# A change to a kernel

A Trainium2 kernel in raw Bass. Each change is traced through the code before it is run; then its result is given, and at the end why.

## The inputs

From the reference program:

~~~python
kernel_name = 'mk_xattn_seq_d2_seqx_r4_d86a6b'
~~~

The reference program's inputs, by name, type and shape:

~~~text
x: float32 [16, 512, 256]
ctx_1024: float32 [16, 64, 256]
itok_BxS_0_255: int32 [16, 512]
L0_xattn_gamma_q: float32 [256]
L0_xattn_gamma_kv: float32 [256]
L0_xattn_Wq: float32 [256, 256]
L0_xattn_Wk: float32 [256, 256]
L0_xattn_Wv: float32 [256, 256]
L0_xattn_Wo: float32 [256, 256]
L1_xattn_Wq: float32 [256, 256]
L1_xattn_bq: float32 [256]
L1_xattn_Wk: float32 [256, 256]
L1_xattn_bk: float32 [256]
L1_xattn_Wv: float32 [256, 256]
L1_xattn_bv: float32 [256]
L1_xattn_Wf: float32 [256, 256]
L1_xattn_bf: float32 [256]
L1_xattn_ln_gamma: float32 [256]
L1_xattn_ln_beta: float32 [256]
~~~

## The kernel

This version passes the check below. Parts that the changes do not touch are left out, as marked.

~~~python
import concourse.bass as bass
from concourse import mybir
from contextlib import ExitStack
B, T, D, K, H = 16, 512, 256, 64, 16
HD = D // H
# ... lines 6 to 19 stand in the diff
    f32r = mybir.dt.float32r
    i32 = mybir.dt.int32
    ALU = mybir.AluOpType
    ACT = mybir.ActivationFunctionType
    AX = mybir.AxisListType
    es = ExitStack()
    with es:
        def sb(name, shape, dt=f32):
            return es.enter_context(nc.sbuf_tensor(name, shape, dt))
        def sem(name):
# ... lines 30 to 72 stand in the diff
        xp_lo = sb("xp_lo", [P, DC, T], f32r)
        smax = sb("smax", [P, TT])
        sdiff = sb("sdiff", [P, TT, K])
        ex = sb("ex", [P, TT, K])
        ssum = sb("ssum", [P, TT])
        rsum = sb("rsum", [P, TT])
        enf = sb("enf", [P, TT, K])
        en = sb("en", [P, TT, 2, K], f32r)
        eT = sb("eT", [P, T], f32r)
        stats = sb("stats", [P, TT, 6])
        mean_gap, nmean2, m2_sum, gap_sq, var = (sb(n, [P, TT]) for n in ("mean_gap", "nmean2", "m2_sum", "gap_sq", "var"))
        rstd = sb("rstd", [P, TT])
# ... lines 85 to 99 stand in the diff
        cmean = sb("cmean", [P, CT])
        crs = sb("crs", [P, CT])
        ps = es.enter_context(nc.psum_tensor("ps", [P, 8, 512], f32))
        consts_in, ctx_in, wk1_in, wv1_in, w0_in, w1_in, x_in, idx_in = map(sem, (
            "consts_in", "ctx_in", "wk1_in", "wv1_in", "w0_in", "w1_in", "x_in", "idx_in"))
        ctxT_in = [sem("ctxT_in0"), sem("ctxT_in1")]
# ... lines 106 to 122 stand in the diff
            "smax_ready", "sdiff_ready", "ex_ready", "ssum_ready", "rsum_ready", "enf_ready", "enh_ready", "en_ready"))
        eT_mm, eT_ready, z_mm = map(sem, ("eT_mm", "eT_ready", "z_mm"))
        stats_ready, parts_ready, gap_ready, var_ready, rstd_ready, nmean_ready, nbias_ready = map(sem, (
            "stats_ready", "parts_ready", "gap_ready", "var_ready", "rstd_ready", "nmean_ready", "nbias_ready"))
        zn_ready, zg_ready, zo_ready, out_done, last_zg, last_zo, last_out_done = map(sem, (
# ... lines 128 to 138 left out
        def steps_turned(engine, head, tail):
# ... lines 140 to 149 left out
            tail(None, B - 1)
            head(None, None, B - 1)
        def first(n):
            return isinstance(n, int) and n == 0
        def is_last(n):
# ... lines 155 to 162 stand in the diff
        def _(sp):
            def weight(name, src, done):
                sp.dma_start(raw[name], src.rearrange("(c p) e -> p c e", p=P)).then_inc(done, 16)
            def load(i):
                sp.dma_start(x_ring[:, i % RING, :, :], xT[i].rearrange("(c p) t -> p c t", p=P)).then_inc(x_in, 16)
                sp.dma_start(idx_ring[:, i % RING, :], idx[i].partition_broadcast(P)).then_inc(idx_in, 16)
            weight("k1", wk1, wk1_in)
            for n in range(2):
                rows = slice(n * 512, (n + 1) * 512)
# ... lines 172 to 182 left out
            weight("q1", wq1, w1_in)
            weight("f1", wf1, w1_in)
            for t, v in ((bf_row, bf1), (lng_row, ln_g), (lnb_row, ln_b)):
                sp.dma_start(t[:, :], v.partition_broadcast(P)).then_inc(w1_in, 16)
# ... lines 187 to 196 stand in the diff
                for odd in range(2):
                    sp.dma_start(vfd[half * K:(half + 1) * K, odd::2, :], vfn[odd * K:(odd + 1) * K, :, :]).then_inc(vfd_in, 16)
            for i in range(2, RING):
                sp.wait_ge(x_in, 16 * i)
                sp.wait_ge(idx_in, 16 * i)
# ... lines 202 to 208 stand in the diff
            for h in range(2):
                sp.wait_ge(last_zo, h + 1)
                sp.dma_start(out[B - 1, 2 * h * P:(2 * h + 2) * P, :].rearrange("(j p) d -> p j d", p=P),
                             zo[:, 2 * h:2 * h + 2, :]).then_inc(last_out_done, 16)
            sp.wait_ge(last_out_done, 16 * 2)
        @block.gpsimd
        def _(pool):
            G = nc.gpsimd
            G.memset(minus_half[:, :], -0.5).then_inc(half_set, 1)
            G.memset(zeros[:, :], 0.0).then_inc(half_set, 1)
            G.memset(k1T[:, :, B * K:], 0.0).then_inc(k1_padded, 1)
            pool.wait_ge(cms_done, CT)
            G.tensor_scalar(cmean[:, :], cms[:, :], 1.0 / D, EPS_RMS, ALU.mult, ALU.add).then_inc(cmean_done, 1)
# ... lines 222 to 248 stand in the diff
                    G.tensor_tensor(rstd[:, :], var[:, :], minus_half[:, 0:TT], ALU.pow).then_inc(rstd_ready, 1)
                    pool.wait_ge(rstd_ready, n + 1)
                    pool.wait_ge(nmean_ready, n + 1)
                    G.tensor_tensor(nbias[:, :], nmean[:, :], rstd[:, :], ALU.mult).then_inc(nbias_ready, 1)
                if f is not None and not last:
                    split_x_lo(f + 1)
                if n is not None and not is_last(n):
# ... lines 256 to 258 left out
                    G.tensor_tensor(zo, zn, lng_row[:, :].unsqueeze(1).broadcast_to([P, TT, D]), ALU.mult).then_inc(zg_ready, 1)
                    pool.wait_ge(zg_ready, n + 1)
                    G.tensor_tensor(zo, zo, lnb_row[:, :].unsqueeze(1).broadcast_to([P, TT, D]), ALU.add).then_inc(zo_ready, 1)
# ... lines 262 to 277 stand in the diff
        def _(pe):
            mm = nc.tensor.matmul
            def result(n, parts):
                if n >= 4:
                    owner = RESULTS[n - 4]
                    pe.wait_ge(prep_act if owner == "act" else prep_dve, copied_until(n - 4, owner))
                for i, (stationary, moving, cols) in enumerate(parts):
                    last = mm(ps[:, 4 + n % 4, 0:cols], stationary, moving, start=(i == 0), stop=(i == len(parts) - 1))
                last.then_inc(prep_mm, 1)
            def transposed(n0, name, src):
                for n in range(2):
                    if name == "k1":
                        pe.wait_ge(ctxT_in[n], 16)
                    for e in range(DC):
                        result(n0 + 2 * n + e, [(raw[name][:, c, e * P:(e + 1) * P], src[:, c, n * 512:(n + 1) * 512], 512)
                                                for c in range(DC)])
# ... lines 294 to 298 left out
            for t in range(CT):
# ... lines 300 to 302 left out
                for c in range(DC):
                    last = nc.tensor.transpose(ps[:, t % 4, c * P:(c + 1) * P], kn[:, t, c * P:(c + 1) * P], ident)
                last.then_inc(knT_mm, 1)
# ... lines 306 to 322 stand in the diff
                        last = mm(ps[:, 6 + t % 2, 0:D], v1T[:, c, t * P:(t + 1) * P], raw["f1"][:, c, :],
                                  start=(c == 0), stop=(c == DC - 1))
                    last.then_inc(vf_mm, 1)
            def product(o, hi, lo, m_hi, m_lo, start, stop, done=None):
                mm(o, hi, m_hi, start=start, stop=False)
                mm(o, lo, m_hi, start=False, stop=False)
                last = mm(o, hi, m_lo, start=False, stop=stop)
                if stop and done is not None:
                    last.then_inc(done, 1)
# ... lines 332 to 369 stand in the diff
                            pe.wait_ge(zn_ready, 2 * b + e - 1)
                        for c in range(DC):
                            if e == 0:
# ... lines 373 to 398 stand in the diff
                        for c in range(DC):
                            i = mm(ps[:, 7, j * P:(j + 1) * P], q1T[:, c, j * P:(j + 1) * P],
# ... lines 401 to 417 stand in the diff
                        mm(ps[:, 6 + j // 2, at:at + P], xpT[:, c, j * P:(j + 1) * P], ident,
                           is_transpose=True, start=(at == 0), stop=False, skip_group_check=True)
# ... lines 420 to 443 stand in the diff
                    back(3)
                    pe.wait_ge(vf_ready, b + 1)
                    for j in range(TT):
                        at = (j % 2) * D
                        for part in (vf_hi, vf_lo):
# ... lines 449 to 457 stand in the diff
            A = nc.scalar.activation
            act.wait_ge(consts_in, 16 * 2)
            act.wait_ge(ctx_in, 16)
            for t in range(CT):
# ... lines 462 to 464 left out
            def copy_out(n, dst, cols, func, **kw):
                act.wait_ge(prep_mm, n + 1)
                return A(dst, ps[:, 4 + n % 4, 0:cols], func, **kw)
            for n0, dst, bias in ((K1, k1T, 3), (V1, v1T, 4)):
                for h in range(2):
                    for e in range(DC):
                        copy_out(n0 + 2 * h + e, dst[:, e, h * 512:(h + 1) * 512], 512, ACT.Gelu,
                                 bias=vec[:, bias, e:e + 1]).then_inc(prep_act, 1)
            for t in range(CT):
                act.wait_ge(knT_mm, t + 1)
                A(knT[:, :, t * P:(t + 1) * P], ps[:, t % 4, 0:D].rearrange("p (c n) -> p c n", c=DC), ACT.Copy).then_inc(knT_cp, 1)
            def split_x_hi(f):
                act.wait_ge(x_in, 16 * f + 16)
# ... lines 478 to 508 stand in the diff
                    if not first(n):
                        act.wait_ge(zg_ready, n)
                    for j in range(TT):
                        i = A(zn[:, j, :], ps[:, 6 + j // 2, (j % 2) * D:(j % 2 + 1) * D], ACT.Identity,
# ... lines 513 to 544 stand in the diff
            V = nc.vector
            dve.wait_ge(consts_in, 16 * 2)
            dve.wait_ge(w0_in, 16 * 3)
            for n, g in (("k0", 1), ("v0", 1), ("q0", 0)):
                for c in range(DC):
                    last = V.tensor_scalar(raw[n][:, c, :], raw[n][:, c, :], vec[:, g, c:c + 1], None, ALU.mult)
                last.then_inc(folded, 1)
            dve.wait_ge(crs_done, 1)
            for t in range(CT):
                V.tensor_scalar(kn[:, t, :], ctx_sb[:, t, :], crs[:, t:t + 1], None, ALU.mult).then_inc(kn_done, 1)
            dve.wait_ge(w1_in, 16 * 6)
            dve.wait_ge(folded, 3)
            for i, n in enumerate(("q0", "o0", "q1")):
# ... lines 558 to 608 stand in the diff
                    V.scalar_tensor_tensor(nmean2[:, :], mean_e, -1.0, mean_o, ALU.mult, ALU.subtract)
                    V.scalar_tensor_tensor(m2_sum[:, :], m2_e, D * LN_EPS, m2_o, ALU.add, ALU.add).then_inc(parts_ready, 1)
                    dve.wait_ge(parts_ready, n + 1)
                    V.scalar_tensor_tensor(gap_sq[:, :], mean_gap[:, :], 0.25, mean_gap[:, :], ALU.mult, ALU.mult).then_inc(gap_ready, 1)
                    V.tensor_scalar(nmean[:, :], nmean2[:, :], 0.5, None, ALU.mult).then_inc(nmean_ready, 1)
# ... lines 614 to 632 stand in the diff
                    dve.wait_ge(sc_mm, b + 1)
                    sc = ps[:, 7, :].rearrange("p (j n) -> p j n", n=P)[:, :, 0:K]
                    def per_row(t):
                        return t[:, :].unsqueeze(2).broadcast_to([P, TT, K])
# ... lines 637 to 640 left out
                    V.tensor_reduce(ssum[:, :], ex[:, :, :], AX.X, ALU.add).then_inc(ssum_ready, 1)
                    dve.wait_ge(ssum_ready, b + 1)
                    V.reciprocal(rsum[:, :], ssum[:, :]).then_inc(rsum_ready, 1)
# ... lines 644 to 682 stand in the diff
                pair = slice(2 * h, 2 * h + 2)
                dve.wait_ge(zn_ready, 2 * (B - 1) + h + 1)
                if h == 0:
                    dve.wait_ge(out_done, 16 * (B - 1))
                V.tensor_tensor(zo[:, pair, :], zn[:, pair, :], lng_row[:, :].unsqueeze(1).broadcast_to([P, 2, D]), ALU.mult).then_inc(last_zg, 1)
                dve.wait_ge(last_zg, h + 1)
                V.tensor_tensor(zo[:, pair, :], zo[:, pair, :], lnb_row[:, :].unsqueeze(1).broadcast_to([P, 2, D]), ALU.add).then_inc(last_zo, 1)
def shape_constants():
    import numpy as np
# ... lines 692 to 705 stand in the diff
    import concourse.bacc as bacc
    from concourse.bass_utils import run_bass_kernel_spmd
    a = {k: np.asarray(v) for k, v in inputs.items()}
    ctx = a["ctx_1024"].reshape(B * K, D)
# ... lines 710 to 726 left out
~~~

## The check

Each version is built for the chip and then run in the instruction-level simulator with its race detector on. The run must end, and the outputs must be finite and agree with the reference within bounds. A version can fail by a data race, a semaphore race, a deadlock, NaN or inf, wrong values, a read of memory that it has not written, or a refusal by the build. The simulator fills memory that was never written with NaN and refuses most reads of bytes that still belong to an earlier tile.

## Change 1, to the kernel above

~~~diff
--- before.py
+++ after.py
@@ -6,14 +6,14 @@
 P = 128
 DC = D // P
 TT = T // P
-PAIRS = H // 2
+SHIFTS = 3
 HPH = H // DC
 EPS_RMS = 1.1920929e-07
 EPS_DEN = 1e-06
 LN_EPS = 1e-05
 CT = B * K // P
 RING = 4
-C_ID, C_HEAD, C_HALF, C_DEN, C_POS, C_EPS, C_END = 0, 128, 136, 138, 234, 236, 237
+C_ID, C_SEL, C_POS, C_EPS, C_END = 0, 128, 224, 227, 228
 def xattn_pair(nc: bass.Bass, xT, ctx, ctxT, idx, vectors, wq0T, wk0T, wv0T, wo0T,
                wq1, wk1, wv1, wf1, bf1, ln_g, ln_b, consts, out):
     f32 = mybir.dt.float32
@@ -30,43 +30,37 @@
             return es.enter_context(nc.semaphore(name))
         cst = sb("cst", [P, C_END])
         ident = cst[:, C_ID:C_ID + P]
-        head_mask = cst[:, C_HEAD:C_HEAD + HPH]
-        half_mask = cst[:, C_HALF:C_HALF + 2]
-        den_sel = cst[:, C_DEN:C_DEN + 96].rearrange("p (s c) -> p s c", s=3)
-        pos = cst[:, C_POS:C_POS + 1]
-        pos1 = cst[:, C_POS + 1:C_POS + 2]
+        sum_sel = cst[:, C_SEL:C_SEL + 96].rearrange("p (g c) -> p g c", g=3)
+        pos = [cst[:, C_POS + s:C_POS + s + 1] for s in range(SHIFTS)]
         den_eps = cst[:, C_EPS:C_EPS + 1]
         vec = sb("vec", [P, 5, DC])
         bf_row = sb("bf_row", [P, D])
         lng_row = sb("lng_row", [P, D])
         lnb_row = sb("lnb_row", [P, D])
         minus_half = sb("minus_half", [P, CT])
-        zeros = sb("zeros", [P, D])
+        zeros = sb("zeros", [P, 2 * D])
         x_ring = sb("x_ring", [P, RING, DC, T])
         idx_ring = sb("idx_ring", [P, RING, T], i32)
-        v0d = sb("v0d", [P, B, D])
+        kv0 = sb("kv0", [P, B, 2, D])
         vfd = sb("vfd", [P, B, D])
         k1T = sb("k1T", [P, DC, B * K + K])
         w_hi = {n: sb("wh_" + n, [P, DC, D], f32r) for n in ("q0", "o0", "q1")}
         w_lo = {n: sb("wl_" + n, [P, DC, D], f32r) for n in ("q0", "o0", "q1")}
-        k0_hi = sb("k0_hi", [P, DC, B * K], f32r)
-        k0_lo = sb("k0_lo", [P, DC, B * K], f32r)
-        kb_hi = sb("kb_hi", [P, DC, HPH * K], f32r)
-        kb_lo = sb("kb_lo", [P, DC, HPH * K], f32r)
-        vblk = sb("vblk", [P, PAIRS, 2 * HD])
+        kv = sb("kv", [P, 2, D], f32r)
+        onehot = sb("onehot", [P, SHIFTS, T], f32r)
         vf_hi = sb("vf_hi", [P, D], f32r)
         vf_lo = sb("vf_lo", [P, D], f32r)
-        above = sb("above", [P, T])
-        mask = sb("mask", [P, T])
         x_hi = sb("x_hi", [P, DC, T], f32r)
         x_lo = sb("x_lo", [P, DC, T], f32r)
-        q0_hi = sb("q0_hi", [P, DC, T], f32r)
-        q0_lo = sb("q0_lo", [P, DC, T], f32r)
-        w = sb("w", [P, PAIRS, T])
-        den_sb = sb("den_sb", [P, T])
-        dmin = sb("dmin", [P, TT])
+        qkp = sb("qkp", [P, 2 * SHIFTS, DC * T])
+        qk = qkp[:, 0:SHIFTS, :].rearrange("p s (c t) -> p s c t", c=DC)
+        att = qkp[:, SHIFTS:2 * SHIFTS, :].rearrange("p s (j d) -> p s j d", j=TT)
+        s_sb = sb("s_sb", [P, T])
+        w = sb("w", [P, SHIFTS, TT, H])
+        den = sb("den", [P, TT, H])
         dcl = sb("dcl", [P, TT, H])
         rden = sb("rden", [P, TT, H])
+        wn = sb("wn", [P, SHIFTS, TT, H])
         o_hi = sb("o_hi", [P, DC, T], f32r)
         o_lo = sb("o_lo", [P, DC, T], f32r)
         xp_hi = sb("xp_hi", [P, DC, T], f32r)
@@ -85,15 +79,18 @@
         nmean = sb("nmean", [P, TT])
         nbias = sb("nbias", [P, TT])
         bufs = sb("bufs", [P, 8, DC * T])
-        xsq, rep_sb, oT, _, xpT, q1T, _, _ = (bufs[:, n, :].rearrange("p (c t) -> p c t", c=DC) for n in range(8))
-        rexp, zn, zo = (bufs[:, n, :].rearrange("p (j d) -> p j d", j=TT) for n in (3, 6, 7))
-        ctx_sb = w[:, 0:4, :].rearrange("p a b -> p (a b)").rearrange("p (t d) -> p t d", d=D)
-        kn = w[:, 4:8, :].rearrange("p a b -> p (a b)").rearrange("p (t d) -> p t d", d=D)
+        xsq, _, _, q0, xpT, q1T, _, _ = (bufs[:, n, :].rearrange("p (c t) -> p c t", c=DC) for n in range(8))
+        zn, zo = (bufs[:, n, :].rearrange("p (j d) -> p j d", j=TT) for n in (6, 7))
+        def rows(t):
+            return t.rearrange("p a b -> p (a b)").rearrange("p (t d) -> p t d", d=D)
+        ctx_sb = rows(qkp[:, 0:2, :])
+        kn = rows(qkp[:, 2:4, :])
         knT = bufs[:, 0:2, :]
-        v0n = bufs[:, 2:4, :].rearrange("p a b -> p (a b)").rearrange("p (t d) -> p t d", d=D)
+        kv_hi = [[rows(t[:, :, :]) for t in pair] for pair in ((xp_hi, xp_lo), (o_hi, o_lo))]
+        kv_lo = [rows(qkp[:, 0:2, :]), rows(qkp[:, 4:6, :])]
         v1T = bufs[:, 4:6, :]
         ctxT_sb = bufs[:, 6:8, :]
-        vfn = bufs[:, 6:8, :].rearrange("p a b -> p (a b)").rearrange("p (t d) -> p t d", d=D)
+        vfn = rows(bufs[:, 6:8, :])
         raw = {n: vfd[:, 2 * i:2 * i + 2, :] for i, n in enumerate(("k0", "v0", "k1", "v1", "f1", "q0", "o0", "q1"))}
         csq = x_ring[:, RING - 1, 0, 0:D]
         cms = sb("cms", [P, CT])
@@ -106,17 +103,14 @@
         folded, weights_hi, weights_ready, cms_done, cmean_done, crs_done, kn_done, knT_mm, knT_cp, half_set, k1_padded = map(sem, (
             "folded", "weights_hi", "weights_ready", "cms_done", "cmean_done", "crs_done", "kn_done", "knT_mm", "knT_cp",
             "half_set", "k1_padded"))
-        prep_mm, prep_act, prep_dve, k0h_cp, v0d_in, vf_mm, vf_copied, vfd_in = map(sem, (
-            "prep_mm", "prep_act", "prep_dve", "k0h_cp", "v0d_in", "vf_mm", "vf_copied", "vfd_in"))
-        kblk_ready, vblk_ready, vfh_ready, vf_ready = map(sem, ("kblk_ready", "vblk_ready", "vfh_ready", "vf_ready"))
-        above_ready, mask_ready, xsq_ready, xh_ready, xl_ready = map(sem, (
-            "above_ready", "mask_ready", "xsq_ready", "xh_ready", "xl_ready"))
-        q0_mm, q0h_ready, q0l_ready, s_mm, relu_done, w_ready = map(sem, (
-            "q0_mm", "q0h_ready", "q0l_ready", "s_mm", "relu_done", "w_ready"))
-        den_mm, num_mm, den_cp, denT_mm, dmin_ready, dcl_ready, rden_ready = map(sem, (
-            "den_mm", "num_mm", "den_cp", "denT_mm", "dmin_ready", "dcl_ready", "rden_ready"))
-        rexp_ready, rep_mm, rep_cp, o_ready, oh_ready, ol_ready = map(sem, (
-            "rexp_ready", "rep_mm", "rep_cp", "o_ready", "oh_ready", "ol_ready"))
+        prep_mm, prep_act, prep_dve, kvh_cp, kv0_in, vf_mm, vf_copied, vfd_in = map(sem, (
+            "prep_mm", "prep_act", "prep_dve", "kvh_cp", "kv0_in", "vf_mm", "vf_copied", "vfd_in"))
+        kv_ready, vfh_ready, vf_ready = map(sem, ("kv_ready", "vfh_ready", "vf_ready"))
+        onehot_ready, xsq_ready, xh_ready, xl_ready = map(sem, ("onehot_ready", "xsq_ready", "xh_ready", "xl_ready"))
+        q0_mm, q0_cp, kg_mm, qk_ready, s_mm, s_cp, sT_mm, w_ready = map(sem, (
+            "q0_mm", "q0_cp", "kg_mm", "qk_ready", "s_mm", "s_cp", "sT_mm", "w_ready"))
+        den_ready, dcl_ready, rden_ready, wn_ready, vg_mm, att_ready, o_mm, oh_ready, ol_ready = map(sem, (
+            "den_ready", "dcl_ready", "rden_ready", "wn_ready", "vg_mm", "att_ready", "o_mm", "oh_ready", "ol_ready"))
         xp_mm, xp_ready, xph_ready, xpl_ready, q1_mm, q1_ready, sc_mm = map(sem, (
             "xp_mm", "xp_ready", "xph_ready", "xpl_ready", "q1_mm", "q1_ready", "sc_mm"))
         smax_ready, sdiff_ready, ex_ready, ssum_ready, rsum_ready, enf_ready, enh_ready, en_ready = map(sem, (
@@ -155,8 +149,8 @@
             return isinstance(n, int) and n == B - 1
         def f32_view(t):
             return t.bitcast(f32)
-        RESULTS = ["act"] * 4 + ["act"] * 4 + ["act"] * CT + ["dve"] * 4
-        K1, V1, V0, K0 = 0, 4, 8, 8 + CT
+        RESULTS = ["act"] * 4 + ["act"] * 4 + ["dve"] * (2 * CT)
+        K1, V1, KV = 0, 4, 8
         def copied_until(n, engine):
             return sum(e == engine for e in RESULTS[:n + 1])
         @block.sync
@@ -187,10 +181,13 @@
             sp.wait_ge(x_in, 16)
             sp.wait_ge(idx_in, 16)
             load(1)
-            sp.wait_ge(prep_act, copied_until(V0 + CT - 1, "act"))
-            for half in range(2):
-                for odd in range(2):
-                    sp.dma_start(v0d[half * K:(half + 1) * K, odd::2, :], v0n[odd * K:(odd + 1) * K, :, :]).then_inc(v0d_in, 16)
+            sp.wait_ge(prep_dve, 2 * CT)
+            for odd in range(2):
+                half = slice(odd * K, (odd + 1) * K)
+                for m in range(2):
+                    for t in range(2):
+                        sp.dma_start(kv0[0:K, 8 * t + odd:8 * t + 8:2, m, :], f32_view(kv_hi[m][t][half, :, :])).then_inc(kv0_in, 16)
+                    sp.dma_start(kv0[K:P, odd::2, m, :], kv_lo[m][half, :, :]).then_inc(kv0_in, 16)
             sp.wait_ge(vf_copied, CT)
             sp.wait_ge(weights_ready, 3)
             for half in range(2):
@@ -202,7 +199,7 @@
                 load(i)
             with sp.Fori(1, B - RING + 1) as read:
                 sp.wait_ge(xp_ready, 2 * read)
-                sp.wait_ge(mask_ready, read)
+                sp.wait_ge(onehot_ready, read)
                 sp.wait_ge(x_in, 16 * read + 16 * (RING - 1))
                 sp.wait_ge(idx_in, 16 * read + 16 * (RING - 1))
                 load(read + (RING - 1))
@@ -222,27 +219,16 @@
             pool.wait_ge(cmean_done, 1)
             pool.wait_ge(half_set, 2)
             G.tensor_tensor(crs[:, :], cmean[:, :], minus_half[:, :], ALU.pow).then_inc(crs_done, 1)
-            def build_kblk(f):
-                for table, blk in ((k0_hi, kb_hi), (k0_lo, kb_lo)):
-                    for g in range(DC):
-                        i = G.tensor_tensor(blk[:, g, :].rearrange("p (h k) -> p h k", k=K),
-                                            f32_view(table[:, g, bass.ts(f, K)]).unsqueeze(1).broadcast_to([P, HPH, K]),
-                                            head_mask.unsqueeze(2).broadcast_to([P, HPH, K]), ALU.mult)
-                i.then_inc(kblk_ready, 1)
-            def build_vblk(f):
-                G.tensor_tensor(vblk[:, :, :].rearrange("p c (j d) -> p c j d", j=2),
-                                v0d[:, f, :].rearrange("p (c j d) -> p c j d", j=2, d=HD),
-                                half_mask.unsqueeze(1).unsqueeze(3).broadcast_to([P, PAIRS, 2, HD]),
-                                ALU.mult).then_inc(vblk_ready, 1)
+            def take_kv(f):
+                G.tensor_tensor(kv[:, :, :].rearrange("p m d -> p (m d)"), kv0[:, f, :, :].rearrange("p m d -> p (m d)"),
+                                zeros[:, :], ALU.add).then_inc(kv_ready, 1)
             def split_x_lo(f):
                 pool.wait_ge(xh_ready, 2 * f + 2)
                 G.tensor_tensor(x_lo[:, :, :], x_ring[:, f % RING, :, :], f32_view(x_hi[:, :, :]), ALU.subtract).then_inc(xl_ready, 2)
             pool.wait_ge(consts_in, 16 * 2)
             split_x_lo(0)
-            pool.wait_ge(v0d_in, 16 * 4)
-            build_vblk(0)
-            pool.wait_ge(prep_dve, copied_until(K0 + 3, "dve"))
-            build_kblk(0)
+            pool.wait_ge(kv0_in, 16 * 12)
+            take_kv(0)
             def step(f, b, n, last=False):
                 if n is not None:
                     pool.wait_ge(var_ready, n + 1)
@@ -262,16 +248,14 @@
                     pool.wait_ge(zo_ready, n + 1)
                     pool.dma_start(out[n].rearrange("(j p) d -> p j d", p=P), zo).then_inc(out_done, 16)
                 if f is not None and not last:
-                    pool.wait_ge(s_mm, 4 * f + 4)
-                    build_kblk(f + 1)
-                    pool.wait_ge(num_mm, f + 1)
-                    build_vblk(f + 1)
+                    pool.wait_ge(vg_mm, 3 * f + 3)
+                    take_kv(f + 1)
                 if f is not None:
                     if b is not None:
                         pool.wait_ge(z_mm, b + 1)
                     else:
                         pool.wait_ge(vfd_in, 16 * 4)
-                    G.tensor_tensor(vf_hi[:, :], vfd[:, f, :], zeros[:, :], ALU.add).then_inc(vfh_ready, 1)
+                    G.tensor_tensor(vf_hi[:, :], vfd[:, f, :], zeros[:, 0:D], ALU.add).then_inc(vfh_ready, 1)
             steps(pool, step)
             pool.wait_ge(out_done, 16 * (B - 1))
         @block.tensor
@@ -306,17 +290,17 @@
             pe.wait_ge(knT_cp, CT)
             pe.wait_ge(folded, 3)
             for t in range(CT):
-                result(V0 + t, [(knT[:, c, t * P:(t + 1) * P], raw["v0"][:, c, :], D) for c in range(DC)])
-            transposed(K0, "k0", knT)
+                for m, name in enumerate(("k0", "v0")):
+                    result(KV + 2 * t + m, [(knT[:, c, t * P:(t + 1) * P], raw[name][:, c, :], D) for c in range(DC)])
             pe.wait_ge(weights_ready, 3)
             pe.wait_ge(k1_padded, 1)
             def final_values(tiles):
                 for t in tiles:
                     if t == 0:
                         pe.wait_ge(w1_in, 16 * 6)
-                        pe.wait_ge(prep_act, copied_until(V0 - 1, "act"))
+                        pe.wait_ge(prep_act, copied_until(KV - 1, "act"))
                     if t < 2:
-                        pe.wait_ge(prep_dve, copied_until(K0 + 3, "dve"))
+                        pe.wait_ge(prep_dve, 2 * CT)
                     else:
                         pe.wait_ge(vf_copied, t - 1)
                     for c in range(DC):
@@ -332,38 +316,43 @@
                 return last
             def weight(name, c, e):
                 return (t[name][:, c, e * P:(e + 1) * P] for t in (w_hi, w_lo))
-            def queries0(half):
-                for c in range(DC):
-                    product(ps[:, half, :], *weight("q0", c, half), x_hi[:, c, :], x_lo[:, c, :], c == 0, c == DC - 1, q0_mm)
-            def scores(f, b, pairs):
-                for c in pairs:
-                    if c == 0:
-                        pe.wait_ge(q0h_ready, 2 * f + 2)
-                        pe.wait_ge(q0l_ready, 2 * f + 2)
-                    if c == 2 and b is not None:
-                        pe.wait_ge(xp_ready, 2 * b + 2)
-                    if c >= 4 and c % 2 == 0:
-                        pe.wait_ge(relu_done, 4 * f + (c - 4) // 2 + 1)
-                    cols = slice((c % 4) * P, (c % 4 + 1) * P)
-                    g = c // 4
-                    last = product(ps[:, c % 4, :], kb_hi[:, g, cols], kb_lo[:, g, cols], q0_hi[:, g, :], q0_lo[:, g, :],
-                                   True, True)
-                    if c % 2:
-                        last.then_inc(s_mm, 1)
+            def picked_keys(f, s, bank0):
+                for g in range(DC):
+                    i = mm(ps[:, bank0 + g, :], kv[:, 0, g * P:(g + 1) * P], onehot[:, s, :], start=True, stop=True)
+                i.then_inc(kg_mm, 1)
+            def picked_values(f, s, bank0):
+                for j in range(TT):
+                    i = mm(ps[:, bank0 + j // 2, (j % 2) * D:(j % 2 + 1) * D], onehot[:, s, j * P:(j + 1) * P], kv[:, 1, :],
+                           start=True, stop=True)
+                i.then_inc(vg_mm, 1)
             def step(f, b, n, last=False):
                 if f is not None:
-                    queries0(0)
+                    pe.wait_ge(kv_ready, f + 1)
+                    pe.wait_ge(onehot_ready, f + 1)
+                    if not first(f):
+                        pe.wait_ge(att_ready, 3 * f)
+                    picked_keys(f, 0, 4)
+                    pe.wait_ge(xh_ready, 2 * f + 2)
+                    pe.wait_ge(xl_ready, 2 * f + 2)
+                    for e in range(DC):
+                        for c in range(DC):
+                            product(ps[:, e, :], *weight("q0", c, e), x_hi[:, c, :], x_lo[:, c, :], c == 0, c == DC - 1, q0_mm)
                     if first(f):
                         final_values(range(0, 4))
                 if b is not None:
-                    for c in range(DC):
-                        pe.wait_ge(oh_ready, 2 * b + c + 1)
-                        pe.wait_ge(ol_ready, 2 * b + c + 1)
-                        for e in range(DC):
+                    pe.wait_ge(oh_ready, 2 * b + 2)
+                    pe.wait_ge(ol_ready, 2 * b + 2)
+                    for e in range(DC):
+                        for c in range(DC):
                             product(ps[:, 2 + e, :], *weight("o0", c, e), o_hi[:, c, :], o_lo[:, c, :], c == 0, c == DC - 1, xp_mm)
                 if f is not None:
-                    pe.wait_ge(kblk_ready, f + 1)
-                    scores(f, b, range(PAIRS))
+                    pe.wait_ge(q0_cp, 2 * f + 2)
+                    picked_keys(f, 1, 0)
+                    pe.wait_ge(qk_ready, 3 * f + 1)
+                    picked_keys(f, 2, 4)
+                    if b is not None:
+                        pe.wait_ge(xp_ready, 2 * b + 2)
+                    picked_values(f, 0, 2)
                 if b is not None:
                     for e in range(DC):
                         if not first(b):
@@ -373,26 +362,21 @@
                                 pe.wait_ge(xph_ready, 2 * b + c + 1)
                                 pe.wait_ge(xpl_ready, 2 * b + c + 1)
                             product(ps[:, 6 + e, :], *weight("q1", c, e), xp_hi[:, c, :], xp_lo[:, c, :], c == 0, c == DC - 1, q1_mm)
-                def numerators(g):
-                    for q in (2, 3, 0, 1):
-                        i = mm(ps[32 * q:32 * q + 32, 4 + g, :], vblk[:, 4 * g + q, :], w[:, 4 * g + q, :],
-                               start=True, stop=True)
-                    return i
-                def denominators(g):
-                    for q in range(4):
-                        i = mm(ps[32 * q:32 * q + 32, 0, :], den_sel[:, g, :], w[:, 4 * g + q, :],
-                               start=(g == 0), stop=(g == DC - 1 and q >= DC))
-                    return i
-                if f is not None:
-                    pe.wait_ge(vblk_ready, f + 1)
-                    if b is not None:
-                        pe.wait_ge(o_ready, 2 * b + 2)
-                    pe.wait_ge(w_ready, 4 * f + 2)
-                    numerators(0)
-                    pe.wait_ge(relu_done, 4 * f + 3)
-                    denominators(0)
+                if f is not None:
+                    pe.wait_ge(qk_ready, 3 * f + 3)
+                    pe.wait_ge(xsq_ready, f + 1)
+                    for g in range(DC):
+                        for s in range(SHIFTS + 1):
+                            i = mm(ps[32 * s:32 * s + 32, 4, :], sum_sel[:, g if s < SHIFTS else 2, :],
+                                   qk[:, s, g, :] if s < SHIFTS else xsq[:, g, :], start=(g == 0), stop=(g == DC - 1))
+                    i.then_inc(s_mm, 1)
+                    picked_values(f, 1, 0)
+                    pe.wait_ge(s_cp, f + 1)
+                    for j in range(TT):
+                        i = nc.tensor.transpose(ps[:, 5, j * P:(j + 1) * P], s_sb[:, j * P:(j + 1) * P], ident)
+                    i.then_inc(sT_mm, 1)
                     if first(f):
-                        final_values(range(4, 6))
+                        final_values(range(4, CT))
                 if b is not None:
                     pe.wait_ge(q1_ready, b + 1)
                     for j in range(TT):
@@ -401,17 +385,9 @@
                                    k1T[:, c, bass.ds(b * K, 2 * K)], start=(c == 0), stop=(c == DC - 1))
                     i.then_inc(sc_mm, 1)
                 if f is not None:
-                    pe.wait_ge(w_ready, 4 * f + 4)
-                    denominators(1)
-                    pe.wait_ge(xsq_ready, f + 1)
-                    for c in range(DC):
-                        i = mm(ps[32 * c:32 * c + 32, 0, :], den_sel[:, 2, :], xsq[:, c, :], start=False, stop=True)
-                    i.then_inc(den_mm, 1)
-                    numerators(1).then_inc(num_mm, 1)
-                    pe.wait_ge(den_cp, f + 1)
-                    for j in range(TT):
-                        i = nc.tensor.transpose(ps[:, 0, j * P:(j + 1) * P], den_sb[:, j * P:(j + 1) * P], ident)
-                    i.then_inc(denT_mm, 1)
+                    pe.wait_ge(w_ready, f + 1)
+                    pe.wait_ge(dcl_ready, f + 1)
+                    picked_values(f, 2, 4)
                 def back(j):
                     for c in range(DC):
                         at = (j % 2) * D + c * P
@@ -420,24 +396,12 @@
                 if b is not None:
                     back(0)
                     back(1)
-                if f is not None and not last:
-                    pe.wait_ge(xh_ready, 2 * f + 4)
-                    pe.wait_ge(xl_ready, 2 * f + 4)
-                    queries0(1)
-                    if first(f):
-                        final_values(range(6, CT))
                 if b is not None:
                     pe.wait_ge(en_ready, b + 1)
                     for j in range(TT):
                         i = nc.tensor.transpose(ps[:, 7, j * P:(j + 1) * P],
                                                 f32_view(en[:, j, :, :]).rearrange("p a k -> p (a k)"), ident)
                     i.then_inc(eT_mm, 1)
-                if f is not None:
-                    for g in range(DC):
-                        pe.wait_ge(rexp_ready, 2 * f + g + 1)
-                        for j in range(TT):
-                            i = nc.tensor.transpose(ps[:, 2 + g, j * P:(j + 1) * P], rexp[:, j, g * P:(g + 1) * P], ident)
-                        i.then_inc(rep_mm, 1)
                 if b is not None:
                     pe.wait_ge(eT_ready, b + 1)
                     back(2)
@@ -449,9 +413,15 @@
                             i = mm(ps[:, 6 + j // 2, at:at + D], eT[:, j * P:(j + 1) * P], part[:, :],
                                    start=False, stop=(part is vf_lo), skip_group_check=True)
                     i.then_inc(z_mm, 1)
-            pe.wait_ge(xh_ready, 2)
-            pe.wait_ge(xl_ready, 2)
-            queries0(1)
+                if f is not None:
+                    for s in range(SHIFTS):
+                        pe.wait_ge(att_ready, 3 * f + s + 1)
+                        for g in range(DC):
+                            for j in range(TT):
+                                i = mm(ps[:, 2 + g, j * P:(j + 1) * P], att[:, s, j, g * P:(g + 1) * P], ident,
+                                       is_transpose=True, start=(s == 0 and j == 0), stop=(s == SHIFTS - 1), skip_group_check=True)
+                            if s == SHIFTS - 1:
+                                i.then_inc(o_mm, 1)
             steps(pe, step)
         @block.scalar
         def _(act):
@@ -478,31 +448,24 @@
                 if not first(f):
                     act.wait_ge(q0_mm, 2 * f)
                 A(x_hi[:, :, :], x_ring[:, f % RING, :, :], ACT.Copy).then_inc(xh_ready, 2)
-            def square(f, k):
-                act.wait_ge(relu_done, 4 * f + k + 1)
-                A(w[:, 2 * k:2 * k + 2, :], w[:, 2 * k:2 * k + 2, :], ACT.Square).then_inc(w_ready, 1)
             split_x_hi(0)
             for t in range(CT):
-                copy_out(V0 + t, v0n[:, t, :], D, ACT.Copy).then_inc(prep_act, 1)
-            for h in range(2):
-                for e in range(DC):
-                    copy_out(K0 + 2 * h + e, k0_hi[:, e, h * 512:(h + 1) * 512], 512, ACT.Copy).then_inc(k0h_cp, 1)
+                for m in range(2):
+                    copy_out(KV + 2 * t + m, kv_hi[m][t // 4][:, t % 4, :], D, ACT.Copy).then_inc(kvh_cp, 1)
             def step(f, b, n, last=False):
                 if f is not None:
-                    for k, g in enumerate((1, 0)):
-                        act.wait_ge(q0_mm, 2 * f + k + 1)
-                        A(q0_hi[:, g, :], ps[:, g, :], ACT.Copy).then_inc(q0h_ready, 1)
+                    for g in range(DC):
+                        act.wait_ge(q0_mm, 2 * f + g + 1)
+                        A(q0[:, g, :], ps[:, g, :], ACT.Copy).then_inc(q0_cp, 1)
                     if not last:
                         split_x_hi(f + 1)
                     if not first(f):
-                        act.wait_ge(den_mm, f)
+                        act.wait_ge(s_mm, f)
                     A(xsq, x_ring[:, f % RING, :, :], ACT.Square).then_inc(xsq_ready, 1)
                 if b is not None:
                     for g in range(DC):
                         act.wait_ge(xp_ready, 2 * b + g + 1)
                         A(xp_hi[:, g, :], xpT[:, g, :], ACT.Copy).then_inc(xph_ready, 1)
-                if f is not None:
-                    square(f, 0)
                 if n is not None:
                     act.wait_ge(z_mm, n + 1)
                     act.wait_ge(nbias_ready, n + 1)
@@ -513,32 +476,27 @@
                               bias=nbias[:, j:j + 1], scale=rstd[:, j:j + 1])
                         if j % 2:
                             i.then_inc(zn_ready, 1)
-                if f is not None:
-                    square(f, 1)
                 if b is not None:
                     for e in range(DC):
                         act.wait_ge(q1_mm, 2 * b + e + 1)
                         i = A(q1T[:, e, :], ps[:, 6 + e, :], ACT.Gelu, bias=vec[:, 2, e:e + 1])
                     i.then_inc(q1_ready, 1)
                 if f is not None:
-                    square(f, 2)
-                    square(f, 3)
+                    act.wait_ge(s_mm, f + 1)
+                    A(s_sb[:, :], ps[:, 4, :], ACT.Relu, bias=den_eps).then_inc(s_cp, 1)
+                    act.wait_ge(sT_mm, f + 1)
+                    A(w[:, :, :, :].rearrange("p s j h -> p j s h"),
+                      ps[:, 5, :].rearrange("p (j s h) -> p j s h", j=TT, h=32)[:, :, 0:SHIFTS, 0:H], ACT.Square).then_inc(w_ready, 1)
                 if b is not None:
                     act.wait_ge(sdiff_ready, b + 1)
                     A(ex[:, :, :], sdiff[:, :, :], ACT.Exp).then_inc(ex_ready, 1)
-                if f is not None:
-                    act.wait_ge(den_mm, f + 1)
-                    A(den_sb[:, :], ps[:, 0, :], ACT.Identity, bias=den_eps).then_inc(den_cp, 1)
                 if b is not None:
                     act.wait_ge(eT_mm, b + 1)
                     A(eT[:, :], ps[:, 7, :], ACT.Copy).then_inc(eT_ready, 1)
                 if f is not None:
                     for g in range(DC):
-                        act.wait_ge(rep_mm, 2 * f + g + 1)
-                        A(rep_sb[:, g, :], ps[:, 2 + g, :], ACT.Copy).then_inc(rep_cp, 1)
-                    for g in range(DC):
-                        act.wait_ge(o_ready, 2 * f + g + 1)
-                        A(o_hi[:, g, :], oT[:, g, :], ACT.Copy).then_inc(oh_ready, 1)
+                        act.wait_ge(o_mm, 2 * f + g + 1)
+                        A(o_hi[:, g, :], ps[:, 2 + g, :], ACT.Copy).then_inc(oh_ready, 1)
             steps(act, step)
         @block.vector
         def _(dve):
@@ -558,51 +516,40 @@
                 V.tensor_copy(w_hi[n][:, :, :], raw[n]).then_inc(weights_hi, 1)
                 dve.wait_ge(weights_hi, i + 1)
                 V.tensor_tensor(w_lo[n][:, :, :], raw[n], f32_view(w_hi[n][:, :, :]), ALU.subtract).then_inc(weights_ready, 1)
-            for h in range(2):
-                for e in range(DC):
-                    dve.wait_ge(k0h_cp, 2 * h + e + 1)
-                    V.tensor_tensor(k0_lo[:, e, h * 512:(h + 1) * 512], ps[:, 4 + (K0 + 2 * h + e) % 4, :],
-                                    f32_view(k0_hi[:, e, h * 512:(h + 1) * 512]), ALU.subtract).then_inc(prep_dve, 1)
+            for t in range(CT):
+                for m in range(2):
+                    dve.wait_ge(kvh_cp, 2 * t + m + 1)
+                    V.tensor_tensor(kv_lo[m][:, t, :], ps[:, 4 + (KV + 2 * t + m) % 4, 0:D],
+                                    f32_view(kv_hi[m][t // 4][:, t % 4, :]), ALU.subtract).then_inc(prep_dve, 1)
             def copy_final_values(tiles):
                 for t in tiles:
                     dve.wait_ge(vf_mm, t + 1)
                     V.tensor_tensor(vfn[:, t, :], ps[:, 6 + t % 2, 0:D], bf_row[:, :], ALU.add).then_inc(vf_copied, 1)
-            def build_mask(f):
+            def build_onehot(f):
                 dve.wait_ge(idx_in, 16 * f + 16)
-                V.tensor_scalar(above[:, :], idx_ring[:, f % RING, :], pos, -1.0, ALU.subtract, ALU.is_ge).then_inc(above_ready, 1)
-                dve.wait_ge(above_ready, f + 1)
-                V.scalar_tensor_tensor(mask[:, :], idx_ring[:, f % RING, :], pos1, above[:, :], ALU.is_le, ALU.mult).then_inc(mask_ready, 1)
-            build_mask(0)
-            def relu_mask(f, k):
-                dve.wait_ge(s_mm, 4 * f + k + 1)
-                V.scalar_tensor_tensor(w[:, 2 * k:2 * k + 2, :], ps[:, 2 * (k % 2):2 * (k % 2) + 2, :], 0.0,
-                                       mask[:, :].unsqueeze(1).broadcast_to([P, 2, T]), ALU.max, ALU.mult).then_inc(relu_done, 1)
+                if not first(f):
+                    dve.wait_ge(vg_mm, 3 * f)
+                for s in range(SHIFTS):
+                    i = V.tensor_scalar(onehot[:, s, :], idx_ring[:, f % RING, :], pos[s], None, ALU.is_equal)
+                i.then_inc(onehot_ready, 1)
+            build_onehot(0)
+            def multiply_keys(f, s, bank0):
+                if s == 0:
+                    dve.wait_ge(q0_cp, 2 * f + 2)
+                    if not first(f):
+                        dve.wait_ge(s_mm, f)
+                dve.wait_ge(kg_mm, 3 * f + s + 1)
+                V.tensor_tensor(qk[:, s, :, :], ps[:, bank0:bank0 + 2, :], q0, ALU.mult).then_inc(qk_ready, 1)
             def head(f, b, n):
-                if f is not None:
-                    for k, g in enumerate((1, 0)):
-                        dve.wait_ge(q0h_ready, 2 * f + k + 1)
-                        V.tensor_tensor(q0_lo[:, g, :], ps[:, g, :], f32_view(q0_hi[:, g, :]), ALU.subtract).then_inc(q0l_ready, 1)
-                    if first(f):
-                        copy_final_values(range(0, 4))
+                if f is not None and first(f):
+                    copy_final_values(range(0, 4))
                 def row_stats(tiles):
                     for j in tiles:
                         i = V.bn_stats(stats[:, j, :], ps[:, 6 + j // 2, (j % 2) * D:(j % 2 + 1) * D])
                     return i
                 if n is not None:
                     dve.wait_ge(z_mm, n + 1)
-                    row_stats(range(0, 2))
-                if b is not None:
-                    for g in range(DC):
-                        dve.wait_ge(xp_mm, 2 * b + g + 1)
-                        V.tensor_tensor(xpT[:, g, :], ps[:, 2 + g, :], x_ring[:, b % RING, g, :], ALU.add).then_inc(xp_ready, 1)
-                if n is not None:
-                    row_stats(range(2, TT)).then_inc(stats_ready, 1)
-                if f is not None:
-                    dve.wait_ge(mask_ready, f + 1)
-                    if not first(f):
-                        dve.wait_ge(num_mm, f)
-                    relu_mask(f, 0)
-                if n is not None:
+                    row_stats(range(TT)).then_inc(stats_ready, 1)
                     dve.wait_ge(stats_ready, n + 1)
                     mean_e, m2_e, mean_o, m2_o = (stats[:, :, i] for i in (1, 2, 4, 5))
                     V.tensor_tensor(mean_gap[:, :], mean_e, mean_o, ALU.subtract)
@@ -614,19 +561,45 @@
                     dve.wait_ge(gap_ready, n + 1)
                     V.scalar_tensor_tensor(var[:, :], m2_sum[:, :], 1.0 / D, gap_sq[:, :], ALU.mult, ALU.add).then_inc(var_ready, 1)
                 if f is not None:
-                    relu_mask(f, 1)
+                    multiply_keys(f, 0, 4)
+                if b is not None:
+                    for g in range(DC):
+                        dve.wait_ge(xp_mm, 2 * b + g + 1)
+                        V.tensor_tensor(xpT[:, g, :], ps[:, 2 + g, :], x_ring[:, b % RING, g, :], ALU.add).then_inc(xp_ready, 1)
                 if b is not None:
                     for g in range(DC):
                         dve.wait_ge(xph_ready, 2 * b + g + 1)
                         V.tensor_tensor(xp_lo[:, g, :], xpT[:, g, :], f32_view(xp_hi[:, g, :]), ALU.subtract).then_inc(xpl_ready, 1)
                 if f is not None:
-                    relu_mask(f, 2)
-                    relu_mask(f, 3)
+                    multiply_keys(f, 1, 0)
+                    multiply_keys(f, 2, 4)
             def tail(f, b, last=False):
-                if f is not None and not last:
-                    build_mask(f + 1)
-                if f is not None and first(f):
-                    copy_final_values(range(4, 6))
+                def attend(s, bank0):
+                    dve.wait_ge(vg_mm, 3 * f + s + 1)
+                    V.tensor_tensor(att[:, s, :, :].rearrange("p j (h d) -> p (j h) d", d=HD),
+                                    ps[:, bank0:bank0 + 2, :].rearrange("p a (h d) -> p (a h) d", d=HD),
+                                    wn[:, s, :, :].rearrange("p j h -> p (j h)").unsqueeze(2).broadcast_to([P, TT * H, HD]),
+                                    ALU.mult).then_inc(att_ready, 1)
+                if f is not None:
+                    dve.wait_ge(w_ready, f + 1)
+                    V.tensor_reduce(den[:, :, :].rearrange("p j h -> p (j h)"), w[:, :, :, :].rearrange("p s j h -> p (j h) s"),
+                                    AX.X, ALU.add).then_inc(den_ready, 1)
+                    dve.wait_ge(den_ready, f + 1)
+                    V.tensor_tensor(dcl[:, :, :], den[:, :, :],
+                                    ps[:, 5, :].rearrange("p (j r) -> p j r", j=TT)[:, :, 96:97].broadcast_to([P, TT, H]),
+                                    ALU.max).then_inc(dcl_ready, 1)
+                    dve.wait_ge(dcl_ready, f + 1)
+                    V.reciprocal(rden[:, :, :], dcl[:, :, :]).then_inc(rden_ready, 1)
+                    dve.wait_ge(rden_ready, f + 1)
+                    V.tensor_tensor(wn[:, :, :, :].rearrange("p s j h -> p s (j h)"), w[:, :, :, :].rearrange("p s j h -> p s (j h)"),
+                                    rden[:, :, :].rearrange("p j h -> p (j h)").unsqueeze(1).broadcast_to([P, SHIFTS, TT * H]),
+                                    ALU.mult).then_inc(wn_ready, 1)
+                    if first(f):
+                        copy_final_values(range(4, CT))
+                    dve.wait_ge(wn_ready, f + 1)
+                    if not first(f):
+                        dve.wait_ge(o_mm, 2 * f)
+                    attend(0, 2)
                 if b is not None:
                     dve.wait_ge(vfh_ready, b + 1)
                     V.tensor_tensor(vf_lo[:, :], vfd[:, b, :], f32_view(vf_hi[:, :]), ALU.subtract).then_inc(vf_ready, 1)
@@ -644,39 +617,20 @@
                     dve.wait_ge(rsum_ready, b + 1)
                     V.tensor_tensor(enf[:, :, :], ex[:, :, :], per_row(rsum), ALU.mult).then_inc(enf_ready, 1)
                 if f is not None:
-                    dve.wait_ge(denT_mm, f + 1)
-                    dT = ps[:, 0, :].rearrange("p (j q r) -> p j q r", j=TT, q=4)
-                    V.tensor_reduce(dmin[:, :], dT[:, :, 0:DC, 4], AX.X, ALU.add).then_inc(dmin_ready, 1)
+                    attend(1, 0)
                 if b is not None:
                     dve.wait_ge(enf_ready, b + 1)
                     V.tensor_copy(en[:, :, 0, :], enf[:, :, :]).then_inc(enh_ready, 1)
-                if f is not None:
-                    dve.wait_ge(dmin_ready, f + 1)
-                    for g in range(DC):
-                        i = V.tensor_tensor(dcl[:, :, HPH * g:HPH * (g + 1)].rearrange("p j (q i) -> p j q i", i=2),
-                                            dT[:, :, :, 2 * g:2 * g + 2],
-                                            dmin[:, :].unsqueeze(2).unsqueeze(3).broadcast_to([P, TT, 4, 2]), ALU.max)
-                    i.then_inc(dcl_ready, 1)
                 if b is not None:
                     dve.wait_ge(enh_ready, b + 1)
                     V.tensor_tensor(en[:, :, 1, :], enf[:, :, :], f32_view(en[:, :, 0, :]), ALU.subtract).then_inc(en_ready, 1)
                 if f is not None:
-                    dve.wait_ge(dcl_ready, f + 1)
-                    V.reciprocal(rden[:, :, :], dcl[:, :, :]).then_inc(rden_ready, 1)
-                    dve.wait_ge(rden_ready, f + 1)
-                    for g in range(DC):
-                        V.tensor_copy(rexp[:, :, g * P:(g + 1) * P].rearrange("p j (h d) -> p j h d", d=HD),
-                                      rden[:, :, g * HPH:(g + 1) * HPH].unsqueeze(3).broadcast_to([P, TT, HPH, HD])
-                                      ).then_inc(rexp_ready, 1)
-                    if first(f):
-                        copy_final_values(range(6, CT))
-                    dve.wait_ge(num_mm, f + 1)
-                    for g in range(DC):
-                        dve.wait_ge(rep_cp, 2 * f + g + 1)
-                        V.tensor_tensor(oT[:, g, :], ps[:, 4 + g, :], rep_sb[:, g, :], ALU.mult).then_inc(o_ready, 1)
+                    attend(2, 4)
+                    if not last:
+                        build_onehot(f + 1)
                     for g in range(DC):
                         dve.wait_ge(oh_ready, 2 * f + g + 1)
-                        V.tensor_tensor(o_lo[:, g, :], oT[:, g, :], f32_view(o_hi[:, g, :]), ALU.subtract).then_inc(ol_ready, 1)
+                        V.tensor_tensor(o_lo[:, g, :], ps[:, 2 + g, :], f32_view(o_hi[:, g, :]), ALU.subtract).then_inc(ol_ready, 1)
             steps_turned(dve, head, tail)
             dve.wait_ge(w1_in, 16 * 6)
             for h in range(2):
@@ -692,14 +646,12 @@
     c = np.zeros((P, C_END), np.float32)
     r = np.arange(P)
     c[r, C_ID + r] = 1.0
-    c[r, C_HEAD + r // HD] = 1.0
-    c[r, C_HALF + r // K] = 1.0
-    for s in range(2):
-        c[r, C_DEN + 32 * s + 2 * s + r // K] = 1.0
-    c[:, C_DEN + 64 + 4] = 16.0 * EPS_DEN / D
-    c[4, C_EPS] = 16.0 * EPS_DEN * EPS_RMS
-    c[:, C_POS] = r % K
-    c[:, C_POS + 1] = r % K + 1
+    for g in range(DC):
+        c[r, C_SEL + 32 * g + HPH * g + r // HD] = 1.0
+    c[:, C_SEL + 64] = 16.0 * EPS_DEN / D
+    for s in range(SHIFTS):
+        c[:, C_POS + s] = r % K - 1 + s
+    c[96, C_EPS] = 16.0 * EPS_DEN * EPS_RMS
     return c
 def kernel(**inputs):
     import numpy as np
~~~

### Trace

1. The hunks in order.
 - Constants: `SHIFTS = 3`, `sum_sel`, three `pos` columns.
 - Buffers: `kv0`, `kv`, `onehot`, `qkp` (`qk` slots 0-2, `att` slots 3-5), `s_sb`, small `w`, `den`, `wn`; `zeros` doubled.
 - Aliases: `ctx_sb`/`kn` on `qkp`, `kv_hi` on `xp_hi/xp_lo/o_hi/o_lo`, `kv_lo` on `qkp` 0:2 and 4:6, `q0` on `bufs` 3.
 - Semaphores: renamed set.
 - SP: 12 DMAs into `kv0`; ring gate `onehot_ready`.
 - Pool: `take_kv`.
 - PE: `picked_keys`, `picked_values`, sums in bank 4, transpose in bank 5, accumulating transposes in banks 2-3.
 - ACT: q0 copy, `s_sb`, `w`, `o_hi`.
 - DVE: one-hot, key products, denominators, `attend`, `o_lo`.
 - Host: constants.

2. Space. In KiB: `kv0` replaces `v0d` (+16), zeros +1, `k0_*` -16, `kb_*` -8, `vblk` -1, `kv` +2, `onehot` +6, masks -4, `q0_*` -8, `w` -15.25, `qkp` +24, `den`/`wn` +1. The net is about -2, so the kernel shrinks.

3. Preparation. `result(KV + 2t + m)` has n = 8..23. n=8..11 wait on ACT copies 4..7. n=12 has owner RESULTS[8]="dve", `copied_until`=1, which is the DVE subtraction of n=8 and follows ACT's `kvh_cp` 1. n=23 waits for 12. Bank 4+n%4 is thus free of both readers.

4. Does `kv_lo[0]` overwrite live `ctx_sb`? It occupies the same slots 0:2. The kn ops read ctx on DVE itself, and the `kvh_cp` wait ahead of the subtractions covers them, through `kn_done`, PE's results and ACT's copy; the ACT square sums precede `crs_done`, which DVE waits for. `kn` (2:4) touches neither `kv_lo`. Closed by `dve.wait_ge(crs_done, 1)` for ACT's reads and by the first `kvh_cp` wait for the kn reads.

5. DMAs. SP waits `prep_dve` 16. Tile 4t..4t+3, half `odd`, is batch 8t+odd step 2: four entries against source [64,4,256]. The lo half: eight tiles to `odd::2`. Count is 2*2*3 = 12, matching `16 * 12`. Sources are bitcast to f32, so nothing casts on this queue. Later overwriters of `xp_hi`, `o_hi` and `qkp` all follow `kv_ready` >= 1 through PE, and Pool issued that only after all 192.

6. Do bank writes of step 0 meet prep readers? `picked_keys(0,0,4)` waits `kv_ready` 1, whose chain goes Pool, SP, `prep_dve` 16; banks 4 and 5 are drained. q0 goes to 0,1, covered by `knT_cp`. `final_values` still waits `prep_dve` 16 for banks 6,7.

7. PE banks in a middle step f, b=f-1, n=f-2 (the step lists are partly left out, but `zn_ready, 2 * b + e - 1` fits that).
 - Banks 4,5 keys s=0 and banks 0,1 q0: after `att_ready` 3f, which covers attend(1,0) and attend(2,4).
 - Banks 2,3 o0 product: after `oh_ready`/`ol_ready` 2b+2.
 - Keys s=1 in 0,1: after `q0_cp` 2f+2. Keys s=2 in 4,5: after `qk_ready` 3f+1.
 - Values s=0 in 2,3: after `xp_ready` 2b+2.
 - Sums in 4 and transpose in 5: after `qk_ready` 3f+3; values s=1 in 0,1 too.
 - Values s=2 in 4,5: `s_cp` covers bank 4, while `w_ready` and `dcl_ready` cover both readers of bank 5.
 - Final transposes in 2,3: after `att_ready` 3f+1.
 No pair of engines is unordered on a bank.

8. Buffer reuse. `q0`(f) write follows q0_mm, issued after `att_ready` 3f, hence after all qk products. `qk` waits `s_mm` f. `att` waits `o_mm` 2f. `w`(f) follows `sT_mm` f+1, again behind `att_ready` 3f. `kv` waits `vg_mm` 3f+3; keys precede in PE's program order, and matmuls complete in order. `onehot`(f+1) waits `vg_mm` 3f+3. `xsq` waits `s_mm` f. `x_lo` is written after `xh_ready`, which follows `q0_mm` 2f. Ring slots: `xp_ready` 2*read implies PE passed `xsq_ready`, and `onehot_ready` read covers idx.

9. Deadlock, step 0. PE reaches `final_values(4..7)`; t=6 needs `vf_copied` 5. DVE has copied 4 in head, and its tail copies start after `w_ready` 1. ACT gives `w_ready` after `sT_mm` 1, issued before those tiles. Then attend(0) needs `vg_mm` 1, already issued. `vf_copied` 8 releases SP for vfd and loads 2, 3; step 0 needs only loads 0 and 1.

10. Deadlock, middle step. DVE multiply s=0 needs q0_cp and kg 3f+1; xpT needs PE's o0 product; PE's `xp_ready` wait comes after keys s=2, so multiply s=2 is fed. ACT's gelu needs q1, issued before sums; ACT then serves `s_cp`, `w`. DVE attend(0), scores, attend(1), en, attend(2): PE issues values s=2 before waiting `en_ready`, needing just `dcl_ready`. `vfh_ready` b+1 came from Pool's previous step. PE's last waits, `att_ready` 3f+3, precede DVE's `oh_ready` wait. At f=15, no `take_kv`, split or one-hot follows; the tail steps have f=None and skip every new block.

11. Counts per f: `kg_mm` 3, `vg_mm` 3, `qk_ready` 3, `att_ready` 3, `q0_mm` 2 (one per e, at stop), `o_mm` 2 (only at s=2). All match their waits.

12. Values. `onehot` picks k = idx+1-s; out of range gives zero columns, and relu(0)²=0, as the old mask did. Partitions K:P carry lo with the same `r % K`, so hi+lo sum. Row 32s + 8g + r//16 is head h of shift s. Row 96 holds the clamp, with bias on 96 only; column 96 of each j group is read unsquared. Score, weight and `attend` layouts agree: (j h) is 64 groups of 16, linear over two banks.

13. Legality. Each DVE op has one PSUM input; Pool touches only SBUF; `pos` is a [P,1] scalar against int32. Sums use quadrants 0,32,64,96 with `start=(g == 0)` each; the zero region is per bank and quadrant, so quadrants do not clear each other.

14. Do transposes accumulate over s? In bank 2+g only s=0,j=0 has start; j=1..3 find clear bits and overwrite; s=1,2 must add. The Trainium skill's PSUM page says 1- or 2-byte transposes never accumulate, while an fp32 transpose sets its bits, and a TensorE write without `first_mm` adds where set. `att` is fp32, so it adds. Builder acceptance of the flags is shown by the existing `back`, with `is_transpose=True`, `start=False` and `skip_group_check=True`.

15. Weighing: no unordered pair, cycle or bad shape was found. The riskiest new access is the accumulating fp32 transpose into banks 2-3, closed by `start=(s == 0 and j == 0)` behind `att_ready`. The remaining doubt is how that sum is modelled. The forecast is a pass.

Verdict before the run: it passes the check (chance of passing: 80 in 100).

### Result

The version passed the check.

## Why change 1 passed

A near version failed with a data race:

~~~text
PsumBankConflict: PSUM bank conflict (core 0): PE WRITE(ps) and the earlier Activation READ(ps) both use PSUM bank 3, partitions 0-31, and nothing orders them: the earlier instruction is Activation instruction #49 and engine PE is only synchronized with Activation instructions through #48.
Prior Instruction I-1141 : ACT Activation wait:S[o_mm]>=2 out=[dt.float32r@o_hi_set+512:[[1024, 128], [1, 512]]] in=[dt.float32@ps_set+1536:[[4096, 128], [1, 512]], 0, 1, 0] func=ActivationFunctionType.Copy  update:S[oh_ready]++1
[cut]
~~~

From that version to this one:

~~~diff
--- before.py
+++ after.py
@@ -341,8 +341,8 @@
                         final_values(range(0, 4))
                 if b is not None:
-                    for c in range(DC):
-                        pe.wait_ge(oh_ready, 2 * b + c + 1)
-                        pe.wait_ge(ol_ready, 2 * b + c + 1)
-                        for e in range(DC):
+                    pe.wait_ge(oh_ready, 2 * b + 2)
+                    pe.wait_ge(ol_ready, 2 * b + 2)
+                    for e in range(DC):
+                        for c in range(DC):
                             product(ps[:, 2 + e, :], *weight("o0", c, e), o_hi[:, c, :], o_lo[:, c, :], c == 0, c == DC - 1, xp_mm)
                 if f is not None:
~~~

`o_hi` and `o_lo` are now taken straight from PSUM: ACT runs `A(o_hi[:, g, :], ps[:, 2 + g, :], ACT.Copy)`, and DVE subtracts from the same bank. The next `o0` product writes `ps[:, 2 + e, :]`. Banks 2 and 3 are therefore free only after both g copies and both subtractions. This version takes `oh_ready` and `ol_ready` to `2 * b + 2` before the first product.

The near version waited for `2 * b + c + 1` with c outermost. At b = 0, c = 0 it waited for 1, then wrote bank 2 (e = 0) and bank 3 (e = 1). The message names the bank 3 reader: the ACT copy with `wait:S[o_mm]>=2`, f = 0, g = 1, which raises `oh_ready` to 2. "only synchronized with Activation instructions through #48" fits a wait for 1. The PE writer's line is cut; it is likely the c = 0, e = 1 product. DVE's g = 1 subtraction was equally uncovered, though not in the printed message.

In the earlier passing kernel the same c-outer waits were enough. There `o_hi` came from `oT` in SBUF, and ACT's last reads of banks 2 and 3, the `rep_sb` copies, stood before the first `oh_ready` increment in its queue.

The rule comes from the message and the Trainium skill's PSUM page: two engines on one bank and quadrant must be ordered.

The trace in hindsight. Step 7 decided it: "Banks 2,3 o0 product: after `oh_ready`/`ol_ready` 2b+2" is the exact cover, though step 15 ranked another access as riskiest. One statement in step 5 is false: "Sources are bitcast to f32". Of the 12 DMAs only the 8 from `kv_hi` are bitcast; the 4 from `kv_lo` read `qkp`, already f32, so nothing casts all the same. Step 7 inferred the f, b, n spacing from the printed wait on `zn_ready`, because the step lists are left out. The pass settles step 15's doubt about how the simulator sums the fp32 transposes into banks 2 and 3, and that the builder takes their flags; it settles nothing about the chip.

To carry over. When a change makes a consumer read a PSUM bank directly instead of an SBUF copy, recheck the next writer of each bank: a wait sized for one operand slice may not cover every reader of every bank the inner loop writes, and each reader on another engine in the same bank and quadrant must be ordered before that write.
